# Graph-attention edge phase: per-table gather semaphores, a finer store of the last edge group, and removal of unused constants

A Trainium2 kernel in raw Bass, reviewed for correctness before it was run.

## The reference

~~~python
import numpy as np
import jax
import jax.numpy as jnp
def _softmax(x, axis=-1):
    return jax.nn.softmax(x, axis=axis)
def _gelu(x):
    return jax.nn.gelu(x, approximate=True)
def _silu(x):
    return jax.nn.silu(x)
def _sigmoid(x):
    return jax.nn.sigmoid(x)
def _layernorm(x, axis=-1, eps=1e-05):
    m = jnp.mean(x, axis=axis, keepdims=True)
    v = jnp.var(x, axis=axis, keepdims=True)
    return (x - m) / jnp.sqrt(v + eps)
def _scatter_add(tgt, idx, src, axis=0):
    return tgt.at[idx].add(src)
def _segment_sum(src, seg, n):
    return jax.ops.segment_sum(src, seg, n)
kernel_name = 'mk_gnn_ffn_d1_gnn_r32_9a3ad0'
def setup_inputs(seed: int=0):
    np.random.seed(seed)
    _w = jnp.asarray
    def _rec_inputs():
        import jax
        import jax.numpy as jnp
        _gk = jax.random.key(seed)
        x = -0.0002117 + 1 * jax.random.normal(jax.random.fold_in(_gk, 1), (10000, 512), jnp.float32)
        src = jax.random.randint(jax.random.fold_in(_gk, 2), (10000,), 0, 10000, jnp.int32)
        dst = jax.random.randint(jax.random.fold_in(_gk, 3), (10000,), 0, 10000, jnp.int32)
        _o = jnp.argsort(dst, stable=True)
        src = src[_o]
        dst = dst[_o]
        return (x, src, dst)
    x, src, dst = _rec_inputs()
    def _L0_gnn_setup():
        import jax, jax.numpy as jnp
        import numpy as np
        N, E, H, D_IN, D_PRIME = (50000, 25000, 8, 512, 64)
        def _segment_softmax(scores, seg, num_segments):
            smax = jax.ops.segment_max(scores, seg, num_segments=num_segments)
            ex = jnp.exp(scores - smax[seg])
            denom = jax.ops.segment_sum(ex, seg, num_segments=num_segments)
            return ex / denom[seg]
        key = jax.random.key(seed)
        ks = jax.random.split(key, 6)
        x = jax.random.normal(ks[0], (N, D_IN), dtype=jnp.float32)
        edge_index = jax.random.randint(ks[1], (2, E), 0, N)
        Ws = jax.random.normal(ks[2], (H, D_IN, D_PRIME), dtype=jnp.float32) * 0.05
        Wb = jax.random.normal(ks[3], (H, D_PRIME), dtype=jnp.float32) * 0.05
        a_w = jax.random.normal(ks[4], (H, 2 * D_PRIME), dtype=jnp.float32) * 0.05
        a_b = jax.random.normal(ks[5], (H,), dtype=jnp.float32) * 0.05
        return dict(x=x, edge_index=edge_index, Ws=Ws, Wb=Wb, a_w=a_w, a_b=a_b)
    _L0_gnn_all = _L0_gnn_setup()
    _L0_gnn_in = {k: v for k, v in _L0_gnn_all.items() if k in ('Ws', 'Wb', 'a_w', 'a_b')}
    del _L0_gnn_all
    def _L0_ffn_setup():
        import jax, jax.numpy as jnp
        import numpy as np
        EPS = 1e-05
        def _bitlinear(x, w):
            w_scale = jnp.clip(jnp.mean(jnp.abs(w)), EPS, None)
            w_q = jnp.clip(jnp.round(w / w_scale), -1.0, 1.0) * w_scale
            w_eff = w + jax.lax.stop_gradient(w_q - w)
            x_scale = 127.0 / jnp.clip(jnp.max(jnp.abs(x), axis=-1, keepdims=True), EPS, None)
            x_q = jnp.clip(jnp.round(x * x_scale), -128.0, 127.0) / x_scale
            x_eff = x + jax.lax.stop_gradient(x_q - x)
            return jnp.einsum('bsi,oi->bso', x_eff, w_eff)
        def _ste_round_clamp_int8(h):
            h_q = jnp.clip(jnp.round(h), -128.0, 127.0)
            return h + jax.lax.stop_gradient(h_q - h)
        key = jax.random.key(seed)
        k1, k2, k3 = jax.random.split(key, 3)
        B, S, D, F = (8, 256, 512, 64)
        x = jax.random.normal(k1, (B, S, D), dtype=jnp.float32)
        w_up = jax.random.normal(k2, (F, D), dtype=jnp.float32) * (1.0 / np.sqrt(D))
        w_down = jax.random.normal(k3, (D, F), dtype=jnp.float32) * (1.0 / np.sqrt(F))
        return {'x': x, 'w_up': w_up, 'w_down': w_down}
    _L0_ffn_all = _L0_ffn_setup()
    _L0_ffn_in = {k: v for k, v in _L0_ffn_all.items() if k in ('w_up', 'w_down')}
    del _L0_ffn_all
    return {'x': x, 'src': src, 'dst': dst, 'L0_gnn_Ws': _L0_gnn_in['Ws'], 'L0_gnn_Wb': _L0_gnn_in['Wb'], 'L0_gnn_a_w': _L0_gnn_in['a_w'], 'L0_gnn_a_b': _L0_gnn_in['a_b'], 'L0_ffn_w_up': _L0_ffn_in['w_up'], 'L0_ffn_w_down': _L0_ffn_in['w_down']}
def reference(x, src, dst, L0_gnn_Ws, L0_gnn_Wb, L0_gnn_a_w, L0_gnn_a_b, L0_ffn_w_up, L0_ffn_w_down):
    import jax
    import jax.numpy as jnp
    def _L0_gnn_ref(x, edge_index, Ws, Wb, a_w, a_b):
        import jax, jax.numpy as jnp
        import numpy as np
        N, E, H, D_IN, D_PRIME = (50000, 25000, 8, 512, 64)
        def _segment_softmax(scores, seg, num_segments):
            smax = jax.ops.segment_max(scores, seg, num_segments=num_segments)
            ex = jnp.exp(scores - smax[seg])
            denom = jax.ops.segment_sum(ex, seg, num_segments=num_segments)
            return ex / denom[seg]
        v_src, v_tgt = (edge_index[0], edge_index[1])
        n = x.shape[0]
        outs = []
        for h in range(Ws.shape[0]):
            Wx = x @ Ws[h] + Wb[h]
            d = Wx.shape[-1]
            s = Wx[v_tgt] @ a_w[h, :d] + Wx[v_src] @ a_w[h, d:] + a_b[h]
            s = jax.nn.leaky_relu(s, negative_slope=0.2)
            alpha = _segment_softmax(s, v_tgt, n)
            outs.append(jax.ops.segment_sum(alpha[:, None] * Wx[v_src], v_tgt, num_segments=n))
        return jnp.stack(outs, axis=1).reshape(n, -1)
    def _L0_ffn_ref(x, w_up, w_down):
        import jax, jax.numpy as jnp
        import numpy as np
        EPS = 1e-05
        def _bitlinear(x, w):
            w_scale = jnp.clip(jnp.mean(jnp.abs(w)), EPS, None)
            w_q = jnp.clip(jnp.round(w / w_scale), -1.0, 1.0) * w_scale
            w_eff = w + jax.lax.stop_gradient(w_q - w)
            x_scale = 127.0 / jnp.clip(jnp.max(jnp.abs(x), axis=-1, keepdims=True), EPS, None)
            x_q = jnp.clip(jnp.round(x * x_scale), -128.0, 127.0) / x_scale
            x_eff = x + jax.lax.stop_gradient(x_q - x)
            return jnp.einsum('bsi,oi->bso', x_eff, w_eff)
        def _ste_round_clamp_int8(h):
            h_q = jnp.clip(jnp.round(h), -128.0, 127.0)
            return h + jax.lax.stop_gradient(h_q - h)
        h = _bitlinear(x, w_up)
        h = jax.nn.relu(h)
        h = _ste_round_clamp_int8(h)
        return _bitlinear(h, w_down)
    edge_index = jnp.stack([src, dst])
    x = x + _L0_gnn_ref(_layernorm(x, axis=-1), edge_index, L0_gnn_Ws, L0_gnn_Wb, L0_gnn_a_w, L0_gnn_a_b)
    x = x + _L0_ffn_ref(_layernorm(x, axis=-1)[None], L0_ffn_w_up, L0_ffn_w_down)[0]
    return x
_drawn_inputs = setup_inputs
def setup_inputs(seed=0):
    import zlib
    import numpy as np
    out = dict(_drawn_inputs(seed))
    spreads = {}
    factors = {'L0_gnn_a_b': 5.637}
    for name, (base, spread) in spreads.items():
        noise = np.random.default_rng([zlib.crc32(name.encode()), seed]).standard_normal(out[name].shape)
        drawn = base * np.exp(spread * noise) if base else spread * noise
        out[name] = jnp.asarray(drawn.astype(out[name].dtype))
    for name, factor in factors.items():
        out[name] = (out[name] * factor).astype(out[name].dtype)
    return out
~~~

## The kernel before

This version passed the check below.

Parts that the change does not touch are left out, as marked.

~~~python
from contextlib import ExitStack
import concourse.bass as bass
from concourse import mybir
ALU = mybir.AluOpType
ACT = mybir.ActivationFunctionType
AX = mybir.AxisListType
F32 = mybir.dt.float32
F32R = mybir.dt.float32r
BF16 = mybir.dt.bfloat16
I32 = mybir.dt.int32
P = 128
BIG = 1.0e30
FAR = 20000
MAGIC = 1.5 * 2.0 ** 23
LN_EPS = 1e-5
Q_EPS = 1e-5
QMAX = 127.0
def wait(eng, sem, value):
    if isinstance(value, int) and value <= 0:
        return
    eng.wait_ge(sem, value)
class Chain:
# ... lines 23 to 30 left out
    def link(self, ins):
        self.need(self.mark(ins))
    def enter(self, turn, per):
        self.start, self.per = self.base + self.n, per
        self.base, self.n = turn * per + self.start, 0
    def leave(self, turns):
        assert self.n == self.per, f"a turn of the loop marks {self.n} results, not {self.per}"
        self.base, self.n = self.start + turns * self.per, 0
def build(nc, x, src, dst, Ws, Wb, a_w, a_b, w_up, w_down, out):
    N, D = x.shape
    H, _, DH = Ws.shape
    F = w_up.shape[0]
    E = src.shape[0]
    C = D // P
    ET = 80
    EP = E // ET
    GR = 4
    NG = ET // GR
    FULL = N // P
    TAIL0 = N - P
    TN = N - FULL * P
    NT = 80
    RW = D + 2 * H
    SW = H + 2
    NQ = NT // 2
    QS = 4
    NG1 = NT // GR
    assert EP * ET == E and H * DH == D and C * P == D and FULL == NT - 2
    rows = nc.dram_tensor("edge_rows", (P * ET + P, RW), F32, kind="Internal").ap()
    dst_table = nc.dram_tensor("dst_table", (N, H), F32, kind="Internal").ap()
    src_table = nc.dram_tensor("src_table", (N, SW), F32, kind="Internal").ap()
    last_edge = nc.dram_tensor("last_edge", (N, 1), I32, kind="Internal").ap()
    with ExitStack() as ctx:
        def sb(name, shape, dt=F32):
            return ctx.enter_context(nc.sbuf_tensor(name, shape, dt))
        def sem(name):
            return ctx.enter_context(nc.semaphore(name))
        bank = [ctx.enter_context(nc.psum_tensor(f"bank{i}", [P, 512], F32)) for i in range(8)]
        xt_ps = bank[0:4]
        proj_ps = bank[2:4]
        sc_ps = bank[4:6]
        misc_ps = bank[6:8]
        identF = sb("identF", [P, P])
        identB = sb("identB", [P, P], BF16)
        shift = sb("shift", [P, P])
        before = sb("before", [P, P])
        inv_d = sb("inv_d", [P, P])
        epsT = sb("epsT", [P, 1])
        warm = sb("warm", [P, 2])
        magicP = sb("magicP", [P, 1])
        magicN = sb("magicN", [P, 1])
        onesB = sb("onesB", [P, P], BF16)
        Wsb = sb("Wsb", [P, C, H, DH])
        awb = sb("awb", [P, H, 2 * DH])
        wbb = sb("wbb", [P, D])
        abb = sb("abb", [P, H])
        prod = sb("prod", [P, C, H, DH])
        Whi = sb("Whi", [P, C, D], F32R)
        Wlo = sb("Wlo", [P, C, D], F32R)
        wts = sb("wts", [P, C, 2 * H])
        wparts = sb("wparts", [P, C, 4 * H], F32R)
        fold2 = sb("fold2", [4 * H, 2 * H])
# ... lines 93 to 101 left out
        src_i = sb("src_i", [P, ET], I32)
        gather_i = sb("gather_i", [P, NG, 2, GR], I32)
        dst_f = sb("dst_f", [P, ET])
        same_next = sb("same_next", [P, ET])
        edge_no = sb("edge_no", [P, ET], I32)
        scat = sb("scat", [P, ET, 2], I32)
        gcol = sb("gcol", [P, ET])
        gates = sb("gates", [P, NG, H, GR + 1])
        headeq = sb("headeq", [P, ET])
        headcnt = sb("headcnt", [P, 1])
        fx = sb("fx", [P, 8])
        fix_idx = sb("fix_idx", [P, 1], I32)
        zero_i = sb("zero_i", [P, FULL], I32)
        scat_ring = sb("scat_ring", [P, 2, GR, 2], I32)
        idx_ring = sb("idx_ring", [P, 2, 2, GR], I32)
        last_sb = sb("last_sb", [P, NT], I32)
        last_ring = sb("last_ring", [P, QS, 2], I32)
# ... lines 119 to 171 left out
        f1 = wbb[:]
        rg = row
        ybuf = xg
        obuf = prod
# ... lines 176 to 181 left out
        qv = sb("qv", [P, QS, 8, 2])
        hid = sb("hid", [P, 2, 2, F])
        hid2 = sb("hid2", [P, 2, 2, F])
        hq = sb("hq", [P, 2, 2, P])
        hqT = sb("hqT", [F, 2, 2 * P], BF16)
        w_in = sem("w_in")
        ffw_in = sem("ffw_in")
        idx_in = sem("idx_in")
        pads_set = sem("pads_set")
        consts_set = sem("consts_set")
        fill_out = sem("fill_out")
        x_got1 = [sem(f"x_got1_{i}") for i in range(QS)]
        tables_out = sem("tables_out")
        last_in = sem("last_in")
        dve_chain = sem("dve_chain")
        pool_chain = sem("pool_chain")
        pool_gate = sem("pool_gate")
        act_chain = sem("act_chain")
        scat_done = [sem(f"scat_done{i}") for i in range(2)]
        scat_ready = sem("scat_ready")
        prod2_ready = sem("prod2_ready")
        Whi_ready = sem("Whi_ready")
        Wlo_ready = sem("Wlo_ready")
        bparts_ready = sem("bparts_ready")
        brow_in = sem("brow_in")
        gcol_ready = sem("gcol_ready")
        gates_ready = sem("gates_ready")
        wsum_ready = sem("wsum_ready")
        wmean_ready = sem("wmean_ready")
        wts_ready = sem("wts_ready")
# ... lines 212 to 214 left out
        s1_done = sem("s1_done")
        s1_copied = sem("s1_copied")
        back_done = sem("back_done")
        kept = sem("kept")
        stats_done = sem("stats_done")
        sum1_done = sem("sum1_done")
        neg1_done = sem("neg1_done")
        sq1_done = sem("sq1_done")
        var_ready = sem("var_ready")
        std1_ready = sem("std1_ready")
        tables_ready = sem("tables_ready")
        x_got2 = [sem(f"x_got2_{i}") for i in range(2)]
        small_got = [sem(f"small_got{i}") for i in range(2)]
        normed = sem("normed")
        scored = sem("scored")
        exped = sem("exped")
        t2_done = sem("t2_done")
        hi2_done = sem("hi2_done")
        lo2_done = sem("lo2_done")
        mm_done = sem("mm_done")
        v_done = sem("v_done")
        group_done = sem("group_done")
        rows_out = [sem(f"rows_out{i}") for i in range(2)]
        aux_ready = sem("aux_ready")
        aux_done = sem("aux_done")
        most_done = sem("most_done")
        mB_ready = sem("mB_ready")
        tern_ready = sem("tern_ready")
# ... lines 243 to 270 left out
        tail_out = sem("tail_out")
        x_main = x[0:FULL * P, :].rearrange("(p j) d -> p j d", j=FULL)
        out_main = out[0:FULL * P, :].rearrange("(p j) d -> p j d", j=FULL)
        rows_v = rows[0:P * ET, :].rearrange("(p t) w -> p t w", t=ET)
        block = ctx.enter_context(nc.Block())
        AMAX, RSTD, IA2, QSC, SUP, A3, X2, SDN = range(8)
        LAGS = 5
# ... lines 278 to 289 left out
        def sq_tile(k):
            return xn[:, k, :]
        def heads(ap):
            return ap.rearrange("p (h d) -> p h d", h=H)
        def over(ap, n):
            return ap.unsqueeze(2).to_broadcast([P, H, n])
        @block.sync
        def _(sp):
            def load(tile, slot, got):
                if isinstance(tile, int) and tile == NT - 2:
                    sp.dma_start(x_in[:, slot, 0, :], x[TAIL0:N, :]).then_inc(got[slot], 16)
                else:
                    sp.dma_start(x_in[:, slot, :, :], x_main[:, bass.ds(tile, 2), :]).then_inc(got[slot], 16)
            def refill1(q, slot):
                sp.wait_ge(lo1_done, 2 * q - 2 * QS + 2)
# ... lines 305 to 315 left out
                load(2 * q, q, x_got1)
            sp.dma_start(up_sb[:], w_up).then_inc(ffw_in, 16)
            sp.dma_start(dn_sb[:], w_down.rearrange("(c k) f -> k c f", k=P)).then_inc(ffw_in, 16)
            with sp.Fori(1, NQ // QS - 1) as i:
                for slot in range(QS):
                    refill1(QS * i + slot, slot)
            for slot in range(QS):
                refill1(NQ - QS + slot, slot)
            sp.wait_ge(bparts_ready, 1)
            for k in range(3):
                sp.dma_start(brow[k:k + 1, :], bpart[:, k, :]).then_inc(brow_in, 16)
            sp.wait_ge(tables_ready, 1)
            for tab, sbt in ((dst_table, dst_tab), (src_table, src_tab)):
                sp.dma_start(tab[0:FULL * P, :].rearrange("(p j) w -> p j w", j=FULL), sbt[:, 0:FULL, :]).then_inc(tables_out, 16)
                sp.dma_start(tab[FULL * P:N, :], sbt[P - TN:P, FULL, :]).then_inc(tables_out, 16)
            for q in range(QS):
                load(2 * q, q, x_got4)
            def rows_store(G, b):
                sp.wait_ge(group_done, G + 1)
                sp.dma_start(rows_v[:, bass.ds(G * GR, GR), :], row[:, b, :, :]).then_inc(rows_out[b], 16)
            with sp.Fori(0, NG // 2 - 1) as i:
                for b in range(2):
                    rows_store(2 * i + b, b)
            rows_store(NG - 2, 0)
            sp.wait_ge(most_done, 1)
            sp.dma_start(rows_v[:, ET - GR:ET - 1, :], row[:, 1, 0:GR - 1, :]).then_inc(rows_out[1], 16)
            sp.wait_ge(group_done, NG)
            sp.dma_start(rows_v[:, ET - 1, :], row[:, 1, GR - 1, :]).then_inc(rows_out[1], 16)
            for r in range(2):
                sp.wait_ge(scat_done[r], 16 * ET // 2)
            sp.dma_start(last_sb[:, 0:FULL], last_edge[0:FULL * P, :].rearrange("(p j) o -> p (j o)", j=FULL)).then_inc(last_in, 16)
            sp.dma_start(last_sb[:, FULL:FULL + 1], last_edge[TAIL0:N, :]).then_inc(last_in, 16)
            def store(q, b):
                sp.wait_ge(o_ready[0], q + 1)
                sp.wait_ge(o_ready[1], q + 1)
                sp.dma_start(out_main[:, bass.ds(2 * q, 2), :], o_pair(b)).then_inc(o_out[b], 16)
            def refill4(q, slot):
                sp.wait_ge(y_ready, q - QS + 1)
# ... lines 354 to 363 left out
            sp.wait_ge(o_ready[0], NQ)
            sp.dma_start(out[FULL * P:N, :], o_tile((NQ - 1) % 2, 0)[P - TN:P, :]).then_inc(tail_out, 16)
            sp.wait_ge(o_out[0], 16 * (NQ // 2))
            sp.wait_ge(o_out[1], 16 * (NQ // 2 - 1))
            sp.wait_ge(tail_out, 16)
        @block.gpsimd
        def _(gp):
            ch = Chain(gp, pool_chain)
            lim_nodes = gp.to_reg(N - 1)
            lim_rows = gp.to_reg(P * ET + P - 1)
            gp.memset(dst_i[:], FAR).then_inc(pads_set, 1)
            gp.memset(nxt_i[:], FAR + 1).then_inc(pads_set, 1)
            gp.memset(prv_i[:], -1).then_inc(pads_set, 1)
            gp.memset(src_i[:], 0).then_inc(pads_set, 1)
            gp.iota(zero_i[:], [[0, FULL]], base=P * ET, channel_multiplier=1).then_inc(pads_set, 1)
            gp.memset(zrow[:], 0.0).then_inc(pads_set, 1)
            gp.iota(edge_no[:], [[1, ET]], base=0, channel_multiplier=ET).then_inc(consts_set, 1)
# ... lines 381 to 395 left out
            gp.dma_start(prv_i[1:EP, :], dst2[0:EP - 1, ET - 1:ET], allow_slow_non_contiguous=True).then_inc(idx_in, 16)
            gp.dma_start(last_edge[0:FULL * P, :].rearrange("(p j) o -> p (j o)", j=FULL), zero_i[:]).then_inc(fill_out, 16)
            gp.dma_start(last_edge[FULL * P:N, :], zero_i[0:TN, 0:1]).then_inc(fill_out, 16)
            gp.dma_start(rows[P * ET:P * ET + P, :], zrow[:]).then_inc(fill_out, 16)
            gp.wait_ge(w_in, 16 * (C + 3))
# ... lines 401 to 404 left out
            LATE = 2
            def scatter_turn(i):
                for r in range(2):
                    if isinstance(i, int):
                        col = slice(i * 2 * GR + r * GR, i * 2 * GR + r * GR + GR)
                    else:
                        col = bass.ds(gp.snap(i * 2 * GR + r * GR), GR)
                    wait(gp, scat_done[r], i * (16 * GR))
                    ch.link(gp.tensor_copy(scat_ring[:, r, :, :], scat[:, col, :]))
                    gp.sem_inc(pool_gate, 1)
                    for k in range(GR):
                        gp.indirect_dma_start(last_edge, bass.IndirectOffsetOnAxis(ap=scat_ring[:, r, k, 0:1], axis=0),
                                              scat_ring[:, r, k, 1:2], None,
                                              bounds_check=lim_nodes, oob_is_err=False).then_inc(scat_done[r], 16)
            scatter_turn(0)
            with gp.Fori(1, ET // (2 * GR) - LATE) as i:
                ch.enter(i - 1, 2)
                scatter_turn(i)
            ch.leave(ET // (2 * GR) - LATE - 1)
            def take_indices(G, b):
                one = slice(G, G + 1) if isinstance(G, int) else bass.ds(gp.snap(G), 1)
                ch.link(gp.tensor_copy(idx_ring[:, b, :, :], gather_i[:, one, :, :].rearrange("p o w s -> p (o w) s")))
                gp.sem_inc(pool_gate, 1)
            def gather_x(b):
                for r in range(GR):
                    gp.indirect_dma_start(xg[:, b, r, :], None, x, bass.IndirectOffsetOnAxis(ap=idx_ring[:, b, 1, r:r + 1], axis=0),
                                          bounds_check=lim_nodes, oob_is_err=False).then_inc(x_got2[b], 16)
            def gather_small(b):
                for r in range(GR):
                    gp.indirect_dma_start(sdst[:, b, r, :], None, dst_table, bass.IndirectOffsetOnAxis(ap=idx_ring[:, b, 0, r:r + 1], axis=0),
                                          bounds_check=lim_nodes, oob_is_err=False).then_inc(small_got[b], 16)
                    gp.indirect_dma_start(ssrc[:, b, r, :], None, src_table, bass.IndirectOffsetOnAxis(ap=idx_ring[:, b, 1, r:r + 1], axis=0),
                                          bounds_check=lim_nodes, oob_is_err=False).then_inc(small_got[b], 16)
            gp.wait_ge(wsum_ready, 1)
            for b in range(2):
                take_indices(b, b)
                gather_x(b)
            gp.wait_ge(Whi_ready, 1)
            gp.tensor_tensor(Wlo[:], Wsb[:].rearrange("p c h d -> p c (h d)"), Whi[:].bitcast(F32), ALU.subtract).then_inc(Wlo_ready, 1)
            ch.link(gp.tensor_copy(bpart[:, 0, :], wbb[0:1, :]))
            ch.link(gp.tensor_tensor(brest[:], wbb[0:1, :], bpart[:, 0, :], ALU.subtract))
            ch.link(gp.tensor_copy(bpart[:, 1, :], brest[:]))
            ch.link(gp.tensor_tensor(brest[:], brest[:], bpart[:, 1, :], ALU.subtract))
            gp.tensor_copy(bpart[:, 2, :], brest[:]).then_inc(bparts_ready, 1)
            gp.wait_ge(gcol_ready, 1)
            ch.link(gp.memset(gates[:], -BIG))
            gp.tensor_copy(gates[:, :, :, 1:GR + 1],
                           gcol[:].rearrange("p (g s) -> p g s", s=GR).unsqueeze(2).to_broadcast([P, NG, H, GR])).then_inc(gates_ready, 1)
            gp.wait_ge(tables_out, 64)
            gp.sem_inc(pool_gate, 1)
            for b in range(2):
                gather_small(b)
            with gp.Fori(1, NG // 2) as i:
                ch.enter(i - 1, 2)
                for b in range(2):
                    G = 2 * i + b
                    gp.wait_ge(scored, G - 1)
                    gp.wait_ge(normed, (G - 1) * GR)
                    take_indices(G, b)
                    gather_small(b)
                    gather_x(b)
            ch.leave(NG // 2 - 1)
            for i in range(ET // (2 * GR) - LATE, ET // (2 * GR)):
                scatter_turn(i)
            ch.link(gp.memset(fixrow[:], 0.0))
            gp.wait_ge(rows_out[0], 16 * (NG // 2))
            gp.wait_ge(rows_out[1], 16 * (NG // 2) + 16)
            gp.sem_inc(pool_gate, 1)
            gp.indirect_dma_start(fixrow[:], None, rows, bass.IndirectOffsetOnAxis(ap=fix_idx[:], axis=0),
                                  bounds_check=lim_rows, oob_is_err=False).then_inc(fix_got, 16)
            gp.wait_ge(fix_ready, 1)
            gp.sem_inc(pool_gate, 1)
            gp.indirect_dma_start(rows, bass.IndirectOffsetOnAxis(ap=fix_idx[:], axis=0), fixrow[:], None,
                                  bounds_check=lim_rows, oob_is_err=False).then_inc(fix_out, 16)
            gp.wait_ge(last_in, 32)
            gp.wait_ge(fix_out, 16)
            def fetch(q, a):
                col = slice(2 * q, 2 * q + 2) if isinstance(q, int) else bass.ds(gp.snap(2 * q), 2)
                wait(gp, y_ready, q - QS + 1)
                ch.link(gp.tensor_copy(last_ring[:, a, :], last_sb[:, col]))
                gp.sem_inc(pool_gate, 1)
                for k in range(2):
                    gp.indirect_dma_start(rg_pair(a)[:, k, :], None, rows, bass.IndirectOffsetOnAxis(ap=last_ring[:, a, k:k + 1], axis=0),
                                          bounds_check=lim_rows, oob_is_err=False).then_inc(rg_got[a], 16)
            def divide(q, a):
                wait(gp, rden_ready, q + 1)
# ... lines 491 to 497 left out
            AHEAD = 2
            def step(s, m, i=None):
                first = isinstance(s, int) and s == 0
                if first:
                    divide(s, m)
# ... lines 503 to 520 left out
        def _(act):
# ... lines 522 to 529 left out
            def group1(g, b):
                more, last = not isinstance(g, int) or g + 1 < NG1, x_in[:, 2 * (1 - b) + 1, 1, :]
                def col(tab):
                    return tab[:, bass.ds(g + 1, 1)]
                if more:
                    for r in range(GR):
                        wait(act, s1_done, g)
                        high1(GR * (g + 1) + r, 1 - b, r)
                        if r == GR - 2:
                            act.activation(junk[:, 0, :], last, ACT.Identity, accum_out=col(xsum)).then_inc(sum1_done, 1)
                    act.wait_ge(sum1_done, g + 2)
                    act.activation(col(xneg), col(xsum), ACT.Copy, scale=-1.0 / D).then_inc(neg1_done, 1)
                if not isinstance(g, int) or g >= 0:
                    scores1(g, b)
                if more:
                    act.wait_ge(neg1_done, g + 2)
                    act.activation(junk[:, 1, :], last, ACT.Square, bias=col(xneg), accum_out=col(xsq)).then_inc(sq1_done, GR)
            group1(-1, 1)
            act.wait_ge(w_in, 16 * (C + 3))
            act.activation(Whi[:], Wsb[:].rearrange("p c h d -> p c (h d)"), ACT.Copy).then_inc(Whi_ready, 1)
            group1(0, 0)
            group1(1, 1)
            with act.Fori(1, NG1 // 2 - 1) as i:
                group1(2 * i, 0)
                group1(2 * i + 1, 1)
            group1(NG1 - 2, 0)
            act.wait_ge(var_ready, 1)
            act.activation(stdT[:], varT[:], ACT.Sqrt, bias=epsT[:]).then_inc(std1_ready, 1)
            group1(NG1 - 1, 1)
            act.activation(warm[:, 0:1], epsT[:], ACT.Exp)
            def norm_tile(t, turn, b, r):
                act.wait_ge(x_got2[b], 16 * GR * turn + 16 * GR)
                act.wait_ge(small_got[b], 32 * GR * turn + 32 * GR)
                wait(act, t2_done, t - 1)
                act.activation(xn[:, r % 2, :], xg[:, b, r, :], ACT.Identity, bias=ssrc[:, b, r, H:H + 1],
                               scale=ssrc[:, b, r, H + 1:H + 2]).then_inc(normed, 1)
            def high2(t, r):
                act.wait_ge(t2_done, t + 1)
                wait(act, mm_done, t - 1)
                act.activation(xThi[:, r % 2, :, 0:P], xt_ps[r % 2][:].rearrange("p (c n) -> p c n", c=C),
                               ACT.Copy).then_inc(hi2_done, 1)
            def exps(G, b):
                act.wait_ge(scored, G + 1)
                act.activation(wc[:, b, :, :, 1:GR + 1], expin[:, b, :, :, :], ACT.Exp).then_inc(exped, 1)
            norm_tile(0, 0, 0, 0)
            exps(0, 0)
            def group(G, turn, b, last=False):
                for r in range(GR):
                    t = G * GR + r
                    high2(t, r)
                    if r < GR - 1:
                        norm_tile(t + 1, turn, b, r + 1)
                    elif not last:
                        norm_tile(t + 1, turn + b, 1 - b, 0)
                    if r == 3 and not last:
                        exps(G + 1, 1 - b)
            group(0, 0, 0)
            group(1, 0, 1)
            with act.Fori(1, NG // 2 - 1) as i:
                group(2 * i, i, 0)
                group(2 * i + 1, i, 1)
            group(NG - 2, NG // 2 - 1, 0)
            act.wait_ge(scored, NG)
            act.activation(mB[:], over(mrun[:, 1, :, GR], P), ACT.Copy).then_inc(mB_ready, 1)
            group(NG - 1, NG // 2 - 1, 1, last=True)
            act.wait_ge(aux_done, 3)
            act.activation(upT[:].rearrange("p c f -> p (c f)"), misc_ps[0][:].bitcast(BF16)[:, 0:C * F], ACT.Copy).then_inc(tern_ready, 1)
# ... lines 597 to 654 left out
        def _(pe):
# ... lines 656 to 711 left out
            def project(t, r):
# ... lines 713 to 720 left out
                for c in range(C):
                    pe.matmul(ps[:], xTlo[:, r % 2, c, 0:P], Whi[:, c, :], start=False, stop=False)
                pe.matmul(ps[:], onesB[0:3, :], brow[:], start=False, stop=True).then_inc(mm_done, 1)
            pe.wait_ge(aux_ready, 2)
            for c in range(C):
# ... lines 726 to 789 left out
                step(s, s % QS)
            with pe.Fori(2, NQ // QS - 1) as i:
                for m in range(QS):
                    step(QS * i + m, m)
            for s in range(NQ - QS, NQ + LAGS):
                step(s, s % QS)
        @block.vector
        def _(ve):
            ch = Chain(ve, dve_chain)
            ve.memset(inv_d[:], 1.0 / D)
            ve.memset(onesB[:], 1.0)
            ve.memset(epsT[:], LN_EPS)
            ve.memset(magicP[:], MAGIC)
            ve.memset(magicN[:], -MAGIC)
            ve.memset(mrun[:], 0.0)
            ve.memset(den[:], 0.0)
            ve.memset(wc[:], 0.0)
            ve.memset(hq[:], 0.0)
            ch.mark(ve.memset(row[:, 1, GR - 1, :], 0.0))
            def tile1(g, t, b, r, slot, loads):
                if r % 2 == 0:
                    ve.wait_ge(x_got1[slot], loads)
                if r < GR - 1:
                    ve.bn_stats(bn_all[:, bass.ds(g, 1), r, :].rearrange("p o s -> p (o s)"), x_in[:, slot, r % 2, :]).then_inc(stats_done, 1)
                ve.wait_ge(hi1_done, t + 1)
                view = (slice(None), b, slice(None), slice(r * P, (r + 1) * P))
                ve.tensor_tensor(xTlo[view], xt_ps[r][:].rearrange("p (c n) -> p c n", c=C), xThi[view].bitcast(F32),
                                 ALU.subtract).then_inc(lo1_done, 1)
            def keep1(g, b):
                ve.wait_ge(back_done, g + 1)
                ve.tensor_copy(raw_s[:, bass.ds(GR * g, GR), :].rearrange("p t s -> p (t s)"),
                               misc_ps[b][:, 0:GR * 2 * H]).then_inc(kept, 1)
            def group1(g, b, loads):
# ... lines 823 to 833 left out
            ch.link(ve.tensor_reduce(wts[:, :, H:2 * H], prod2, AX.X, ALU.add))
            ve.sem_inc(wsum_ready, 1)
            ve.wait_ge(idx_in, 16 * 5)
            ve.wait_ge(consts_set, 4)
            ch.mark(ve.tensor_copy(dst_f[:], dst_i[:]))
            by_group = (tab[:].rearrange("p (g s) -> p g s", s=GR) for tab in (dst_i, src_i))
            ch.mark(ve.tensor_scalar(gather_i[:, :, 0, :], next(by_group), float(N - 1), None, ALU.min))
            ch.mark(ve.tensor_copy(gather_i[:, :, 1, :], next(by_group)))
# ... lines 842 to 898 left out
            tables(NT - 2 * GR, NT).then_inc(tables_ready, 1)
            first, last = dst_f[:, 0:1], dst_f[:, ET - 1:ET]
            ch.link(ve.tensor_scalar(headeq[:], dst_f[:], first, 0.0, ALU.is_equal, ALU.add, accum_out=headcnt[:]))
            ch.mark(ve.tensor_copy(fx[:, 0:1], edge_no[:, 0:1]))
# ... lines 903 to 909 left out
            ch.link(ve.scalar_tensor_tensor(fix_idx[:], fx[:, 6:7], 1.0, fx[:, 5:6], ALU.subtract, ALU.add))
            ch.mark(ve.tensor_copy(dB[:, 0, :], last.to_broadcast([P, P])))
            ch.mark(ve.tensor_copy(dB[:, 1, :], first.to_broadcast([P, P])))
            ve.wait_ge(ffw_in, 32)
            ch.mark(ve.tensor_reduce(asum[0:F, 0:1], up_sb[:], AX.X, ALU.add, apply_absolute_value=True))
            ch.link(ve.tensor_reduce(asum[:, 1:2], dn_sb[:].rearrange("p c f -> p (c f)"), AX.X, ALU.add, apply_absolute_value=True))
            ve.sem_inc(aux_ready, 1)
            ve.wait_ge(aux_done, 1)
            ch.link(ve.tensor_scalar(egate[:], misc_ps[0][:, 0:P], last, 1.0, ALU.is_equal, ALU.subtract))
            ch.mark(ve.tensor_scalar(egate[:], egate[:], BIG, None, ALU.mult))
            ch.mark(ve.scalar_tensor_tensor(cmask[:], misc_ps[0][:, P:2 * P], last, before[:], ALU.is_equal, ALU.mult))
            ve.wait_ge(aux_done, 2)
            ch.link(ve.tensor_scalar(wsc[:], misc_ps[1][:, 0:2], 1.0 / F, Q_EPS, ALU.mult, ALU.max))
# ... lines 923 to 929 left out
            ch.link(ve.scalar_tensor_tensor(dt2, dn2, whalf[:, 0, 1:2], tern[:, 0:C * F], ALU.is_gt, ALU.subtract))
            ve.sem_inc(aux_ready, 1)
            def low2(t, r):
                ve.wait_ge(hi2_done, t + 1)
                wait(ve, mm_done, t - 1)
                view = (slice(None), r % 2, slice(None), slice(0, P))
                ve.tensor_tensor(xTlo[view], xt_ps[r % 2][:].rearrange("p (c n) -> p c n", c=C), xThi[view].bitcast(F32),
                                 ALU.subtract).then_inc(lo2_done, 1)
            def scores(G, turn, b):
                gate = gates[:, bass.ds(G, 1), :, :].rearrange("p o h s -> p (o h) s")
                s = score[:, b, :, 1:GR + 1]
                m = mrun[:, b, :, :]
                ve.wait_ge(small_got[b], 32 * GR * turn + 32 * GR)
                ch.mark(ve.tensor_copy(score[:, b, :, 0], mrun[:, 1 - b, :, GR]))
                mark = ch.mark(ve.tensor_tensor(s, sdst[:, b, :, :].rearrange("p s h -> p h s"),
                                                ssrc[:, b, :, 0:H].rearrange("p s h -> p h s"), ALU.add))
                yield
                ch.need(mark)
                mark = ch.mark(ve.scalar_tensor_tensor(s, s, 0.2, s, ALU.mult, ALU.max))
                yield
                ch.need(mark)
                mark = ch.mark(ve.tensor_tensor_scan(m.rearrange("p h s -> p (h s)"), gate.rearrange("p h s -> p (h s)"),
                                                     score[:, b, :, :].rearrange("p h s -> p (h s)"), 0.0, ALU.add, ALU.max))
                yield
                ch.need(mark)
# ... lines 955 to 959 left out
                yield
            def weights(G, turn, b):
                w, c = wc[:, b, 0, :, :], wc[:, b, 1, :, :]
                ve.wait_ge(exped, G + 1)
                mark = ch.mark(ve.tensor_copy(w[:, :, 0], den[:, 1 - b, :, GR]))
                yield
                ch.need(mark)
                mark = ch.mark(ve.tensor_tensor_scan(den[:, b, :, :].rearrange("p h s -> p (h s)"), c.rearrange("p h s -> p (h s)"),
                                                     w.rearrange("p h s -> p (h s)"), 0.0, ALU.mult, ALU.add))
                yield
                wait(ve, rows_out[b], 16 * turn)
                ch.mark(ve.tensor_copy(row[:, b, :, D + H:RW].rearrange("p s h -> p h s"), mrun[:, b, :, 1:GR + 1]))
                ch.need(mark)
                ch.mark(ve.tensor_copy(row[:, b, :, D:D + H].rearrange("p s h -> p h s"), den[:, b, :, 1:GR + 1]))
                yield
            def fold(t, b, r, small, last):
                prev = row[:, b, r - 1, 0:D] if r > 0 else row[:, 1 - b, GR - 1, 0:D]
                if r == GR - 1 and last:
                    ve.wait_ge(most_done, 1)
                elif r > 0:
                    ch.need(fold.mark)
                ch.mark(ve.tensor_tensor(heads(carry[:, r % 2, :]), heads(prev), over(wc[:, b, 1, :, r + 1], DH), ALU.mult))
                next(small, None)
                ve.wait_ge(mm_done, t + 1)
                ve.tensor_tensor(heads(vbuf[:, r % 2, :]), heads(proj_ps[r % 2][:]), over(wc[:, b, 0, :, r + 1], DH), ALU.mult).then_inc(v_done, 1)
                if not last or r < GR - 2:
                    low2(t + 2, r)
                else:
                    next(small, None)
                next(small, None)
                ve.wait_ge(v_done, t + 1)
                ins = ve.tensor_tensor(row[:, b, r, 0:D], carry[:, r % 2, :], vbuf[:, r % 2, :], ALU.add)
                if r == GR - 1:
                    ins.then_inc(group_done, 1)
                elif r == GR - 2 and last:
                    ins.then_inc(most_done, 1)
                else:
                    fold.mark = ch.mark(ins)
                    next(small, None)
            mlast, dlast = mrun[:, 1, :, GR], den[:, 1, :, GR]
            def early_cross():
                yield
                ve.wait_ge(aux_done, 4)
                for k in range(2):
                    v = mB[:, 4 * k:4 * k + 4, :]
                    mark = ch.mark(ve.tensor_tensor(v, sc_ps[k][:].rearrange("p (h q) -> p h q", h=4),
                                                    egate[:].unsqueeze(1).to_broadcast([P, 4, P]), ALU.add))
# ... lines 1007 to 1012 left out
                yield
            def group(G, turn, b, last=False):
                small = early_cross() if last else scores(G + 1, turn + b, 1 - b)
                for r in range(GR):
                    if r == 2 and not last:
                        for _ in small:
                            pass
                        small = weights(G + 1, turn + b, 1 - b)
                    if r == 0 and (not isinstance(G, int) or G > 0):
                        ve.wait_ge(group_done, G)
                    fold(G * GR + r, b, r, small if r != 2 or last else iter(()), last)
                for _ in small:
                    pass
# ... lines 1026 to 1033 left out
            group(1, 0, 1)
            with ve.Fori(1, NG // 2 - 1) as i:
                ch.enter(i - 1, 34)
                group(2 * i, i, 0)
                group(2 * i + 1, i, 1)
            ch.leave(NG // 2 - 2)
            group(NG - 2, NG // 2 - 1, 0)
            group(NG - 1, NG // 2 - 1, 1, last=True)
            ve.wait_ge(group_done, NG)
            ch.need(ch.base + ch.n)
            ve.wait_ge(cross_exp, 1)
# ... lines 1045 to 1061 left out
            ve.sem_inc(fix_ready, 1)
            def step(s, m, turn):
                def on(q):
                    return not isinstance(q, int) or 0 <= q < NQ
# ... lines 1066 to 1078 left out
                if first:
                    ve.wait_ge(rg_got[a0], 32 * turn(0) + 32)
                    mk["den"] = ch.mark(ve.tensor_scalar(rden[:, a0, :, :], rg_pair(a0)[:, :, D:D + H], 0.5, None, ALU.max))
                if hidden:
                    ve.wait_ge(relu_ready, s - 3)
                    ve.tensor_scalar(h1, hid[:, a4 % 2, :, :], QMAX, MAGIC, ALU.min, ALU.add).then_inc(h1_ready, 1)
                if scale:
                    ve.wait_ge(qs_ready, s - 2)
# ... lines 1087 to 1089 left out
                if fin:
                    ve.wait_ge(dn_done, s - 4)
                    wait(ve, o_out[a5 % 2], 16 * ((s - 5) // 2) if isinstance(s, int) else 32 * turn.i + 16 * ((m - 5) // 2))
                    ve.scalar_tensor_tensor(o_tile(a5 % 2, 0), proj_ps[0][:], qv[:, a5, SDN, 0:1], y_pair(a5)[:, 0, :],
                                            ALU.mult, ALU.add).then_inc(o_ready[0], 1)
# ... lines 1095 to 1120 left out
                if resid:
                    ve.wait_ge(agg_ready, s)
                    ve.wait_ge(x_got4[a1], 16 * turn(1) + 16)
                    resid_tile(0)
                    wait(ve, o_ready[1], s - 4)
# ... lines 1126 to 1159 left out
_INS = ["x", "src", "dst", "L0_gnn_Ws", "L0_gnn_Wb", "L0_gnn_a_w", "L0_gnn_a_b", "L0_ffn_w_up", "L0_ffn_w_down"]
def kernel(**inputs):
# ... lines 1162 to 1166 left out
    for name in _INS:
        a = np.ascontiguousarray(inputs[name])
        arrays[f"in_{name}"] = a
        args.append(nc.dram_tensor(f"in_{name}", a.shape, mybir.dt.from_np(a.dtype), kind="ExternalInput").ap())
    out = nc.dram_tensor("out", arrays["in_x"].shape, F32, kind="ExternalOutput").ap()
# ... lines 1172 to 1174 left out
~~~

## The change

The change lets the edge phase start and drain sooner. The source and destination node tables get their own store and gather semaphores, so source gathers can start once the source table is in DRAM. ScalarE then normalises edge rows without waiting for destination scores that it never reads. The last group's rows leave in three stores instead of two, paced by a `most_done` that now counts two steps. `magicP` and `act_chain` are dropped as unused.

~~~diff
--- before.py
+++ after.py
@@ -76,9 +76,8 @@
         before = sb("before", [P, P])
         inv_d = sb("inv_d", [P, P])
         epsT = sb("epsT", [P, 1])
         warm = sb("warm", [P, 2])
-        magicP = sb("magicP", [P, 1])
         magicN = sb("magicN", [P, 1])
         onesB = sb("onesB", [P, P], BF16)
         Wsb = sb("Wsb", [P, C, H, DH])
         awb = sb("awb", [P, H, 2 * DH])
@@ -190,14 +189,14 @@
         pads_set = sem("pads_set")
         consts_set = sem("consts_set")
         fill_out = sem("fill_out")
         x_got1 = [sem(f"x_got1_{i}") for i in range(QS)]
-        tables_out = sem("tables_out")
+        src_table_out = sem("src_table_out")
+        dst_table_out = sem("dst_table_out")
         last_in = sem("last_in")
         dve_chain = sem("dve_chain")
         pool_chain = sem("pool_chain")
         pool_gate = sem("pool_gate")
-        act_chain = sem("act_chain")
         scat_done = [sem(f"scat_done{i}") for i in range(2)]
         scat_ready = sem("scat_ready")
         prod2_ready = sem("prod2_ready")
         Whi_ready = sem("Whi_ready")
@@ -223,9 +222,10 @@
         var_ready = sem("var_ready")
         std1_ready = sem("std1_ready")
         tables_ready = sem("tables_ready")
         x_got2 = [sem(f"x_got2_{i}") for i in range(2)]
-        small_got = [sem(f"small_got{i}") for i in range(2)]
+        src_got = [sem(f"src_got{i}") for i in range(2)]
+        dst_got = [sem(f"dst_got{i}") for i in range(2)]
         normed = sem("normed")
         scored = sem("scored")
         exped = sem("exped")
         t2_done = sem("t2_done")
@@ -324,11 +324,11 @@
             sp.wait_ge(bparts_ready, 1)
             for k in range(3):
                 sp.dma_start(brow[k:k + 1, :], bpart[:, k, :]).then_inc(brow_in, 16)
             sp.wait_ge(tables_ready, 1)
-            for tab, sbt in ((dst_table, dst_tab), (src_table, src_tab)):
-                sp.dma_start(tab[0:FULL * P, :].rearrange("(p j) w -> p j w", j=FULL), sbt[:, 0:FULL, :]).then_inc(tables_out, 16)
-                sp.dma_start(tab[FULL * P:N, :], sbt[P - TN:P, FULL, :]).then_inc(tables_out, 16)
+            for tab, sbt, done in ((src_table, src_tab, src_table_out), (dst_table, dst_tab, dst_table_out)):
+                sp.dma_start(tab[0:FULL * P, :].rearrange("(p j) w -> p j w", j=FULL), sbt[:, 0:FULL, :]).then_inc(done, 16)
+                sp.dma_start(tab[FULL * P:N, :], sbt[P - TN:P, FULL, :]).then_inc(done, 16)
             for q in range(QS):
                 load(2 * q, q, x_got4)
             def rows_store(G, b):
                 sp.wait_ge(group_done, G + 1)
@@ -337,9 +337,11 @@
                 for b in range(2):
                     rows_store(2 * i + b, b)
             rows_store(NG - 2, 0)
             sp.wait_ge(most_done, 1)
-            sp.dma_start(rows_v[:, ET - GR:ET - 1, :], row[:, 1, 0:GR - 1, :]).then_inc(rows_out[1], 16)
+            sp.dma_start(rows_v[:, ET - GR:ET - 2, :], row[:, 1, 0:GR - 2, :]).then_inc(rows_out[1], 16)
+            sp.wait_ge(most_done, 2)
+            sp.dma_start(rows_v[:, ET - 2, :], row[:, 1, GR - 2, :]).then_inc(rows_out[1], 16)
             sp.wait_ge(group_done, NG)
             sp.dma_start(rows_v[:, ET - 1, :], row[:, 1, GR - 1, :]).then_inc(rows_out[1], 16)
             for r in range(2):
                 sp.wait_ge(scat_done[r], 16 * ET // 2)
@@ -428,14 +430,16 @@
             def gather_x(b):
                 for r in range(GR):
                     gp.indirect_dma_start(xg[:, b, r, :], None, x, bass.IndirectOffsetOnAxis(ap=idx_ring[:, b, 1, r:r + 1], axis=0),
                                           bounds_check=lim_nodes, oob_is_err=False).then_inc(x_got2[b], 16)
-            def gather_small(b):
+            def gather_src(b):
+                for r in range(GR):
+                    gp.indirect_dma_start(ssrc[:, b, r, :], None, src_table, bass.IndirectOffsetOnAxis(ap=idx_ring[:, b, 1, r:r + 1], axis=0),
+                                          bounds_check=lim_nodes, oob_is_err=False).then_inc(src_got[b], 16)
+            def gather_dst(b):
                 for r in range(GR):
                     gp.indirect_dma_start(sdst[:, b, r, :], None, dst_table, bass.IndirectOffsetOnAxis(ap=idx_ring[:, b, 0, r:r + 1], axis=0),
-                                          bounds_check=lim_nodes, oob_is_err=False).then_inc(small_got[b], 16)
-                    gp.indirect_dma_start(ssrc[:, b, r, :], None, src_table, bass.IndirectOffsetOnAxis(ap=idx_ring[:, b, 1, r:r + 1], axis=0),
-                                          bounds_check=lim_nodes, oob_is_err=False).then_inc(small_got[b], 16)
+                                          bounds_check=lim_nodes, oob_is_err=False).then_inc(dst_got[b], 16)
             gp.wait_ge(wsum_ready, 1)
             for b in range(2):
                 take_indices(b, b)
                 gather_x(b)
@@ -449,27 +453,33 @@
             gp.wait_ge(gcol_ready, 1)
             ch.link(gp.memset(gates[:], -BIG))
             gp.tensor_copy(gates[:, :, :, 1:GR + 1],
                            gcol[:].rearrange("p (g s) -> p g s", s=GR).unsqueeze(2).to_broadcast([P, NG, H, GR])).then_inc(gates_ready, 1)
-            gp.wait_ge(tables_out, 64)
-            gp.sem_inc(pool_gate, 1)
             for b in range(2):
-                gather_small(b)
+                if b == 0:
+                    gp.wait_ge(src_table_out, 32)
+                    gp.sem_inc(pool_gate, 1)
+                gather_src(b)
+                if b == 0:
+                    gp.wait_ge(dst_table_out, 32)
+                    gp.sem_inc(pool_gate, 1)
+                gather_dst(b)
             with gp.Fori(1, NG // 2) as i:
                 ch.enter(i - 1, 2)
                 for b in range(2):
                     G = 2 * i + b
                     gp.wait_ge(scored, G - 1)
                     gp.wait_ge(normed, (G - 1) * GR)
                     take_indices(G, b)
-                    gather_small(b)
+                    gather_src(b)
+                    gather_dst(b)
                     gather_x(b)
             ch.leave(NG // 2 - 1)
             for i in range(ET // (2 * GR) - LATE, ET // (2 * GR)):
                 scatter_turn(i)
             ch.link(gp.memset(fixrow[:], 0.0))
             gp.wait_ge(rows_out[0], 16 * (NG // 2))
-            gp.wait_ge(rows_out[1], 16 * (NG // 2) + 16)
+            gp.wait_ge(rows_out[1], 16 * (NG // 2 - 1) + 16 * 3)
             gp.sem_inc(pool_gate, 1)
             gp.indirect_dma_start(fixrow[:], None, rows, bass.IndirectOffsetOnAxis(ap=fix_idx[:], axis=0),
                                   bounds_check=lim_rows, oob_is_err=False).then_inc(fix_got, 16)
             gp.wait_ge(fix_ready, 1)
@@ -558,9 +568,9 @@
             group1(NG1 - 1, 1)
             act.activation(warm[:, 0:1], epsT[:], ACT.Exp)
             def norm_tile(t, turn, b, r):
                 act.wait_ge(x_got2[b], 16 * GR * turn + 16 * GR)
-                act.wait_ge(small_got[b], 32 * GR * turn + 32 * GR)
+                act.wait_ge(src_got[b], 16 * GR * turn + 16 * GR)
                 wait(act, t2_done, t - 1)
                 act.activation(xn[:, r % 2, :], xg[:, b, r, :], ACT.Identity, bias=ssrc[:, b, r, H:H + 1],
                                scale=ssrc[:, b, r, H + 1:H + 2]).then_inc(normed, 1)
             def high2(t, r):
@@ -798,9 +808,8 @@
             ch = Chain(ve, dve_chain)
             ve.memset(inv_d[:], 1.0 / D)
             ve.memset(onesB[:], 1.0)
             ve.memset(epsT[:], LN_EPS)
-            ve.memset(magicP[:], MAGIC)
             ve.memset(magicN[:], -MAGIC)
             ve.memset(mrun[:], 0.0)
             ve.memset(den[:], 0.0)
             ve.memset(wc[:], 0.0)
@@ -938,9 +947,10 @@
             def scores(G, turn, b):
                 gate = gates[:, bass.ds(G, 1), :, :].rearrange("p o h s -> p (o h) s")
                 s = score[:, b, :, 1:GR + 1]
                 m = mrun[:, b, :, :]
-                ve.wait_ge(small_got[b], 32 * GR * turn + 32 * GR)
+                ve.wait_ge(src_got[b], 16 * GR * turn + 16 * GR)
+                ve.wait_ge(dst_got[b], 16 * GR * turn + 16 * GR)
                 ch.mark(ve.tensor_copy(score[:, b, :, 0], mrun[:, 1 - b, :, GR]))
                 mark = ch.mark(ve.tensor_tensor(s, sdst[:, b, :, :].rearrange("p s h -> p h s"),
                                                 ssrc[:, b, :, 0:H].rearrange("p s h -> p h s"), ALU.add))
                 yield
@@ -973,10 +983,10 @@
                 ch.mark(ve.tensor_copy(row[:, b, :, D:D + H].rearrange("p s h -> p h s"), den[:, b, :, 1:GR + 1]))
                 yield
             def fold(t, b, r, small, last):
                 prev = row[:, b, r - 1, 0:D] if r > 0 else row[:, 1 - b, GR - 1, 0:D]
-                if r == GR - 1 and last:
-                    ve.wait_ge(most_done, 1)
+                if r >= GR - 2 and last:
+                    ve.wait_ge(most_done, r - GR + 3)
                 elif r > 0:
                     ch.need(fold.mark)
                 ch.mark(ve.tensor_tensor(heads(carry[:, r % 2, :]), heads(prev), over(wc[:, b, 1, :, r + 1], DH), ALU.mult))
                 next(small, None)
@@ -990,9 +1000,9 @@
                 ve.wait_ge(v_done, t + 1)
                 ins = ve.tensor_tensor(row[:, b, r, 0:D], carry[:, r % 2, :], vbuf[:, r % 2, :], ALU.add)
                 if r == GR - 1:
                     ins.then_inc(group_done, 1)
-                elif r == GR - 2 and last:
+                elif r >= GR - 3 and last:
                     ins.then_inc(most_done, 1)
                 else:
                     fold.mark = ch.mark(ins)
                     next(small, None)
~~~

## The check

The check is the build for the chip, then a run in the instruction-level simulator with its race detector on. The run must end, and the outputs must be finite and agree with the reference within bounds. The ways it can end:

A. it passes
B. a data race: two accesses to the same memory (SBUF, PSUM or DRAM) that nothing orders, a PSUM bank conflict among them
C. a semaphore race: a wait that different increments can meet, or an increment or clear that is not ordered with a wait and can change what the wait sees
D. deadlock or hang: instructions wait on each other for ever, whether the build finds the cycle, the simulator stops, or the run times out
E. NaN or inf turns up in an output or on the way
F. wrong values: finite, but they differ from the reference by more than the check allows
G. a read of memory that was never written or still holds another tile's data, or an access out of bounds
H. the build refuses the kernel: no space, an operand or instruction that the hardware rules do not allow, or a check of the builder such as low-precision accumulation
I. the chip stops the program with an error

## The review, before the run

Constants used below: ET=80, GR=4, NG=20.

**Last group in `fold` (most delicate).**
- With `last`, r=0 still takes `fold.mark = ch.mark(ins)`, and r=1 still takes `ch.need(fold.mark)`.
- r=1 and r=2 now do `ins.then_inc(most_done, 1)`, because `r >= GR - 3` and r=3 is caught earlier by `group_done`.
- The waits are `ve.wait_ge(most_done, r - GR + 3)`: r=2 waits for 1 and r=3 waits for 2. Each matches the row written one step before, so `prev` is always complete.
- `carry` and `vbuf` have two slots. r=2 reuses slot 0, whose reader (r=0) was waited for at r=1. r=3 reuses slot 1, whose reader (r=1) is covered by `most_done` 1.
- r=1 no longer marks the chain with its row write. The fixed mark count `ch.enter(i - 1, 34)` is inside a loop that never passes `last`. The later `ch.need(ch.base + ch.n)` adapts to the new count.
- r=1 also makes one fewer `next(small, None)`. The `aux_done` 4 wait is still reached at the second `next` in r=0. The visible `early_cross` work carries its own marks, and `for _ in small: pass` drains the remainder. A later step only delays work on which no wait in this group's `fold` depends, so it closes no cycle.

**Row stores on SP.**
- `most_done` 1 releases slots 0:2 to rows 76..77, `most_done` 2 releases slot 2 to row 78, and `group_done` NG releases slot 3 to row 79. The regions are disjoint in SBUF and in DRAM.
- Columns D and up were written by `weights(19, 9, 1)` before r=0's mark. r=1's `ch.need` passes that mark, so they are complete before `most_done` reaches 1.
- `rows_out[1]` receives 9 loop stores plus 3, which is 192. The new wait `16 * (NG // 2 - 1) + 16 * 3` is also 192.
- `rows_out[0]` receives 10 stores, which is 160, as waited for.
- The `weights` wait of 16·9=144 cannot be met by a tail store. SP issues tail stores only after `most_done`, which comes later on VectorE.
- `rg = row` is refilled only after Pool has passed these totals.

**Table stores.** Each of `src_table_out` and `dst_table_out` gets two increments of 16, and Pool waits for 32 before the first gather from that table. The full count is required, so both DMAs have landed. Pool is in order, so later gathers inherit both waits. SP waits on nothing from Pool between the two tables, so there is no cycle.

**Gather semaphores.**
- Each turn adds four DMAs per slot to each semaphore, which is 64. The waits `16 * GR * turn + 16 * GR` give 64, 128, up to 640 over turns 0..9.
- `scores` waits for both semaphores, and `norm_tile` waits for `src_got` alone. ScalarE reads only `ssrc[:, b, r, H:H + 2]`, so it needs no more.
- Refilling `ssrc`, `sdst` and `idx_ring` for G waits for `scored >= G - 1` and `normed >= (G - 1) * GR`. The first implies that VectorE consumed both small gathers of G-2. The second implies that ScalarE consumed its x rows and `ssrc`.
- No gather of the next turn can satisfy an earlier wait, because its issue follows the consumers.

**ScalarE running ahead.** `xn` is guarded by `t2_done` and `xThi` by `mm_done`, both unchanged. `src_got` still follows `tables_ready`, so phase-one buffers and banks stay ordered. `exps` still follows `scored`, hence the destination gather.

**Build.** Shapes of the split store follow the existing `ET - 1` form. Two semaphores are added net and one small SBUF tensor goes. A leftover use of `magicP`, `act_chain`, `tables_out` or `small_got` in an elided part would stop the build; none appears in the visible code. `pool_gate` gets one more increment, and no visible wait counts it.

**Numerics.** No arithmetic changes.

The least trusted place is the last group's `fold`, with its shared step generator and the renumbered `most_done`. The counts close there. The remaining risk lies in elided users of the altered semaphores or names.

Chances: A 89%, B 4%, C 2%, D 2%, E 0.5%, F 1%, G 0.5%, H 1%, I 0%.

Forecast: A

## The result

The version passed the check.

## Why

The run ended, the race detector found no race and the outputs agreed. No run with a part left out is shown, so what follows is reasoning from the code.

**The last group.** Two counters have to agree on who signals which step.
- r=1 and r=2 each add one to `most_done`. r=2 waits for 1 and r=3 for 2 through `ve.wait_ge(most_done, r - GR + 3)`.
- The second increment comes from an instruction placed after the wait for the first. The value 1 can therefore only mean that r=1 is finished, and 2 can only mean that r=2 is.
- r=1 no longer marks the chain with its row write. Had the first condition stayed `r == GR - 1`, r=2 would have called `ch.need(fold.mark)` with r=0's mark. It would then have read r=1's row as `prev` with nothing to order the read.

**Stores of that group.** The value 1 releases slots 0 and 1, 2 releases slot 2, and `group_done` releases slot 3.
- r=1 waits for r=0's mark before it writes, so `most_done` 1 covers both slots.
- The columns from D on were written and marked in the group before, so the same wait covers them.
- Storing slots 0:3 on the value 1 would have read slot 2 with nothing to order the read after r=2's write.

**Total before the fix-up gather.** `rows_out[1]` gets nine loop stores and three tail stores, 12 × 16 = 192. The wait `16 * (NG // 2 - 1) + 16 * 3` is also 192. The old expression gives 176. Pool could then have gathered from `rows` while one store was still in flight, and increments of several stores could have met the wait.

**Split gather semaphores.** Each turn issues four DMAs per slot and table, which is 64, and the waits are `16 * GR * turn + 16 * GR`.
- Keeping the factor 32 would have asked for increments that never come, and the kernel would have hung.
- Keeping one shared semaphore with the smaller threshold would have let destination increments meet a source wait.
- The refill of a slot for G stands behind `gp.wait_ge(scored, G - 1)` and `gp.wait_ge(normed, (G - 1) * GR)`. Both readers of `ssrc` have finished with G-2 by then, and later increments cannot meet an older wait.

**Dropping the destination wait on ScalarE.** `norm_tile` reads `xg` and two columns of `ssrc`. It still waits for `x_got2`, and now for `src_got` in place of `small_got`. `scores`, the reader of `sdst`, waits for both small-gather semaphores.

**Table stores.** Each table has two stores and a wait for 32, which is the full sum. Pool reaches `gather_src` and `gather_dst` only after the matching wait, and all later gathers follow in its program order.

The evidence does not settle which of these orders the detector exercised closely, nor whether the change saves any time. The completed build and run show that no use of the removed names remained to stop the build, and that the extra `pool_gate` increment did no harm in this run.

## On a chip

The Trainium skill's DMA page says that up to 16 engines finish one transfer independently and that only the full count proves the data landed. The DMA waits that the change rewrites ask for full sums, but no run on a chip and no timing is shown.

## The review in hindsight

The forecast was right. The deciding step was working out every renumbered counter against its producers: `most_done` 1 and 2 against r=1 and r=2, and 192 against nine plus three stores. The review did the same for 64 per turn against four gathers per slot. It also looked past equal sums to identity, asking whether a tail store or a gather of the next turn could meet an older wait. It closed both by showing that the later issue follows the consumer.

The review noticed that r=1 lost one chain mark and one `next(small, None)`. It checked the fixed count of 34 and the drain of the generator rather than taking them as unchanged. It left elided uses of the removed names as an open risk, which was fair, and the build settled that.

## What to carry to other kernels

When one semaphore is split by producer, recount the increments per turn for each new one, and check that every reader waits for each buffer it touches and may safely drop the rest. When a store is cut into more DMAs, recompute the total that later readers wait for, because an intermediate value does not tell which bytes have landed. When a step stops signalling through one counter and starts using another, move the waits of the steps that depend on it in the same edit, including the guards on reused ring slots.
